# A change to a kernel

A Trainium2 kernel in Tile. Each change is traced through the code before it is run; then its result is given, and at the end why.

## The inputs

From the reference program:

~~~python
kernel_name = 'mk_conv_seq_d1_conv_nhwc128_f3ea0d'
~~~

The reference program's inputs, by name, type and shape:

~~~text
x: float32 [2, 256, 128, 128]
L0_conv_ln_t_w: float32 [128]
L0_conv_ln_t_b: float32 [128]
L0_conv_t_wi: float32 [384, 128]
L0_conv_t_bi: float32 [384]
L0_conv_t_wo: float32 [128, 128]
L0_conv_t_bo: float32 [128]
L0_conv_ln_f_w: float32 [128]
L0_conv_ln_f_b: float32 [128]
L0_conv_f_wi: float32 [384, 128]
L0_conv_f_bi: float32 [384]
L0_conv_f_wo: float32 [128, 128]
L0_conv_f_bo: float32 [128]
L0_conv_ln_n_w: float32 [128]
L0_conv_ln_n_b: float32 [128]
L0_conv_w1: float32 [512, 128]
L0_conv_b1: float32 [512]
L0_conv_w2: float32 [128, 512]
L0_conv_b2: float32 [128]
~~~

## The kernel

This version passes the check below. Parts that the changes do not touch are left out, as marked.

~~~python
import math
from contextlib import ExitStack
from functools import partial
import concourse.bass as bass
import concourse.tile as tile
from concourse import mybir
from concourse.masks import make_identity
from concourse._compat import with_exitstack
F32 = mybir.dt.float32
BF16 = mybir.dt.bfloat16
I32 = mybir.dt.int32
AF = mybir.ActivationFunctionType
ALU = mybir.AluOpType
AX = mybir.AxisListType
PSUM = bass.MemoryType.PSUM
DRAM = bass.MemoryType.DRAM
P = 128
H = 4
D = 32
# ... lines 20 to 22 left out
NT = 4
GA = 8
GB = 16
RUN = 32
TURNED = 4
SAFE = 30.0
# ... lines 29 to 34 stand in the diff
    pass
def load_constants(ctx, tc, x, t_wiT, t_woT, f_wiT, f_woT, w1T, w2T, cols, rows):
    nc = tc.nc
    B, T, FB, C = x.shape
    k = Consts()
    k.NI = w1T.shape[1] // P
    const = ctx.enter_context(tc.tile_pool(name="const", bufs=1))
# ... lines 42 to 44 left out
    def tokens(g, n, queues):
        for i in range(NT):
            f = i // (T // P) * NT + g
            queues[i % 2].dma_start(k.x0[rows_of(i), :, g : g + n], BoundedPath.of_times(x[0], i, slice(f, f + n)))
# ... lines 49 to 72 left out
    k.ones = const.tile([P, P], F32, name="ones")
# ... lines 74 to 81 left out
def shifted_path(tc, k, x, out):
    nc = tc.nc
    B, T, FB, C = x.shape
    NI = k.NI
    NC_T = T // P
    scale = 1.0 / math.sqrt(D)
    with ExitStack() as ctx:
        gconst = ctx.enter_context(tc.tile_pool(name="gconst", bufs=1))
        xpool = ctx.enter_context(tc.tile_pool(name="gx", bufs=3))
        work = ctx.enter_context(tc.tile_pool(name="gwork", bufs=3))
        small = ctx.enter_context(tc.tile_pool(name="gsmall", bufs=6))
        ps_s = ctx.enter_context(tc.tile_pool(name="gps_s", bufs=2, space=PSUM))
        ps = ctx.enter_context(tc.tile_pool(name="gps", bufs=4, space=PSUM))
# ... lines 95 to 98 left out
        for n in (0, 2):
            nc.gpsimd.affine_select(
                out=mask_t[:, n, :], in_=mask_t[:, n, :], compare_op=ALU.is_ge, fill=NEG, base=0,
                pattern=[[-1, P]], channel_multiplier=1,
# ... lines 103 to 105 left out
        for s in (1, -1):
            nc.gpsimd.affine_select(
                out=mask_f, in_=mask_f, compare_op=ALU.is_ge, fill=NEG, base=BAND,
                pattern=[[0, NT], [-s, P]], channel_multiplier=s,
# ... lines 110 to 117 left out
        def norm_transposed(src, w_col, b_col):
            stats = small.tile([P, NT, 6], F32, name="stats")
            mv = small.tile([P, NT, 2], F32, name="mv")
# ... lines 121 to 133 left out
            xnT = work.tile([P, NT * P], F32, name="xnT")
            nc.scalar.activation(xnT, xp, AF.Identity, bias=col(b_col), scale=col(w_col))
            return xnT
        def attention(src, dst, which, banks, mask, exp_after):
            c0 = 5 * which
            xnT = norm_transposed(src, c0, c0 + 1)
            wi, wo = k.wiT[which], k.woT[which]
            qp = ps.tile([P, NT * P], F32, name="qp", tag="ps")
            nc.tensor.matmul(qp, wi[:, 0:C], xnT, start=True, stop=True)
            qT = work.tile([P, NT * P], F32, name="qT")
            nc.scalar.activation(qT, qp, AF.Identity, bias=bqs[which], scale=scale)
            kp = ps.tile([P, NT * P], F32, name="kp", tag="ps")
            nc.tensor.matmul(kp, wi[:, C : 2 * C], xnT, start=True, stop=True)
            kT = work.tile([P, NT * P], F32, name="kT")
            nc.scalar.activation(kT, kp, AF.Identity, bias=col(c0 + 3), scale=1.0)
            vp = ps.tile([P, NT, C], F32, name="vp", tag="ps")
# ... lines 150 to 156 left out
            for bi, (rows_, _) in enumerate(banks):
                nb = sum(len(ks) for _, _, ks in rows_)
                nr = len(rows_)
                for hp in range(H // 2):
                    sp = ps_s.tile([P, 2, 512], F32, name="sp")
# ... lines 162 to 227 left out
            for bi, (_, cols_) in enumerate(banks):
                for c, (ki, n, m, qi) in enumerate(cols_):
                    first = c == 0 or qi >= cols_[c - 1][3] + cols_[c - 1][2]
# ... lines 231 to 237 left out
            oT = work.tile([P, NT * P], F32, name="oT")
            nc.scalar.activation(oT, op, AF.Identity, bias=col(c0 + 4), scale=1.0)
            yp = ps.tile([P, NT, C], F32, name="yp", tag="ps")
# ... lines 241 to 277 left out
        for b in range(B):
            x1v = k.x1[b].rearrange("t f c -> f t c")
            outv = out[b].rearrange("t f c -> f t c")
            for t0 in range(0, T, GB):
# ... lines 282 to 293 left out
                for g in range(0, GB, NT):
                    cur = x2[:, g : g + NT, :]
                    xnT = norm_transposed(lambda i: cur[:, i, :], 10, 11)
# ... lines 297 to 320 left out
class Group:
    four = None
    def __init__(self, path, src, dst, before=None, store=None):
        self.path, self.src, self.dst = path, src, dst
        self.before, self.store = before, store
# ... lines 326 to 328 left out
    def bias(self):
        pass
    def statistics(self):
        path, vector = self.path, self.path.vector
        self.mv = self.means()
# ... lines 334 to 336 left out
        for i in range(NT):
            vector.bn_aggr(self.mv[:, i, :], stats[:, i, :])
    def means(self):
        if self.four is None:
            return self.path.small.tile([P, NT, 2], F32, name="mv", bufs=16)
        if self is self.four.groups[0]:
            mvs = self.path.small.tile([P, NT * NT, 2], F32, name="mvs", bufs=3)
            self.four.mv = mvs[:, 0 : NT * len(self.four.groups)]
        return self.four.part(self.four.mv, self)
    def root(self):
        path, gpsimd = self.path, self.path.gpsimd
        self.rstd = path.small.tile([P, NT], F32, name="rstd", bufs=16)
        gpsimd.tensor_scalar(self.rstd, self.mv[:, :, 1], EPS, None, ALU.add)
        gpsimd.tensor_tensor(self.rstd, self.rstd, path.k.mhalf, ALU.pow)
    def root_by_scalar(self, to=None):
        path, n = self.path, self.mv.shape[1]
        ln = path.small.tile([P, n], F32, name=f"lnv{n}")
# ... lines 354 to 365 stand in the diff
        vector.scalar_tensor_tensor(t, self.mv[:, :, 1], EPS, y, ALU.add, ALU.mult)
        vector.scalar_tensor_tensor(t, t, -0.5, y, ALU.mult, ALU.mult)
        if n == NT:
            self.rstd = path.small.tile([P, NT], F32, name="rstd", bufs=16)
        else:
            self.rstd = path.small.tile([P, NT * NT], F32, name="rstds", bufs=3)[:, 0:n]
        vector.scalar_tensor_tensor(self.rstd, t, 1.5, y, ALU.add, ALU.mult)
    def normalize(self):
        path, vector = self.path, self.path.vector
        row = D + 1
        run = 5 * row
        xh = path.work.tile([P, NT * run], F32, name="xh", bufs=2)
        self.xh = xh.rearrange("p (t c w) -> p c t w", t=NT, w=row)[:, 0:H, :, 0:D]
        for i in range(NT):
            a = i == NT - 1
            to = i * run - a * row
            vector.tensor_scalar(
                xh[:, to : to + run].rearrange("p (c w) -> p c w", w=row)[:, :, 0:D], self.src(i, a * D),
                self.mv[:, i, 0:1], self.rstd[:, i : i + 1], ALU.subtract, ALU.mult,
            )
    def turn(self):
        path = self.path
        z = path.work.tile([P, H, P], F32, name="z", bufs=2)
# ... lines 389 to 394 left out
    def fetch(self):
        path = self.path
        self.xnT = path.work.tile([P, NT * P], F32, name="xnT")
        path.sync.dma_start(self.xnT, self.turned.rearrange("c a i x -> (c a) (i x)"))
    def normalize_flat(self):
        path = self.path
        self.xh = path.work.tile([P, NT, P], F32, name="xh", bufs=2)
        for i in range(NT):
            path.vector.tensor_scalar(
                self.xh[:, i], self.src()[:, i], self.mv[:, i, 0:1], self.rstd[:, i : i + 1], ALU.subtract, ALU.mult
            )
    def turn_by_tensor(self, bank, engine):
        path = self.path
        self.turned = path.bank([P, NT, NT, D], "turn", bank)
        for i in range(NT):
            path.tensor.matmul(
                self.turned[:, i].rearrange("p i q -> p (i q)"), self.xh[:, i], path.k.ident, start=True, stop=True
            )
        self.xnT = path.work.tile([P, NT * P], F32, name="xnT")
        to = self.xnT.rearrange("p (i t q) -> p t i q", i=NT, q=D)
        (engine.copy if engine is path.scalar else engine.tensor_copy)(to, self.turned)
    def first_half(self):
        pass
    def first_function(self):
        pass
    def first_mask(self):
        pass
    def second_half(self):
        pass
    def second_function(self):
# ... lines 425 to 431 stand in the diff
    def take_key(self):
        pass
    def values(self):
        pass
    def take_values(self):
        pass
    def weigh(self):
        pass
    def invert(self):
        pass
    def divide(self):
        pass
    def output(self):
        pass
    def finish(self):
        pass
class Four(Group):
    def __init__(self, path, groups):
        self.path, self.groups = path, groups
        for group in groups:
            group.four = self
    def part(self, tile, group):
        i = self.groups.index(group) * NT
        return tile[:, i : i + NT]
    def refine(self):
        super().refine()
        for group in self.groups:
# ... lines 459 to 477 stand in the diff
        path.scalar.activation(self.qT, self.qp, AF.Identity, bias=path.k.bq[self.which], scale=1.0)
    def take_key(self):
        path = self.path
        self.kT = path.work.tile([P, NT * P], F32, name="kT")
        path.scalar.copy(self.kT, self.kp)
    def values(self):
        path = self.path
# ... lines 485 to 491 stand in the diff
        path.scalar.copy(self.v, self.vp)
    def invert(self):
        path = self.path
        ln = path.work.tile([P, NT * P], F32, name="ln", bufs=2)
        path.scalar.activation(ln, self.rp, AF.Ln)
        self.r0 = path.work.tile([P, NT * P], F32, name="r0", bufs=2)
        path.scalar.activation(self.r0, ln, AF.Exp, scale=-1.0)
    def invert_exactly(self):
# ... lines 500 to 506 stand in the diff
            u = path.work.tile([P, NT * P], F32, name="u", bufs=2)
            vector.tensor_tensor(by_rows(u), by_tile(self.op), by_tile(self.r), ALU.mult)
            vector.tensor_scalar(self.oT, u, -1.0, None, ALU.mult)
            return
# ... lines 511 to 544 stand in the diff
        for s in range(2):
# ... lines 546 to 621 stand in the diff
    by_vector = 1
    def scores(self, heads):
        path = self.path
        self.sp = {h: path.bank([P, NT * P], "sp") for h in heads}
        for i in range(NT):
            for e in range(2):
                keys = slice(e * HALF, (e + 1) * HALF)
                a = i * P + e * (HALF - BAND)
                q = slice(a, a + HALF + BAND)
                for h in heads:
                    r = rows_of(h)
                    path.tensor.matmul(
                        self.sp[h][keys, q], self.kT[r, i * P + e * HALF : i * P + (e + 1) * HALF], self.qT[r, q],
                        start=True, stop=True,
                    )
    def first_function(self):
        path = self.path
        for h in range(H - self.by_vector, H):
            sp = self.sp[h].rearrange("p (i q) -> p i q", i=NT)
            path.vector.scalar_tensor_tensor(
                sp, sp, LIMIT, path.band.unsqueeze(1).to_broadcast([P, NT, P]), ALU.min, ALU.add
            )
        for h in range(H):
            path.scalar.activation(self.p[:, h].rearrange("p i q -> p (i q)"), self.sp[h], AF.Exp)
    def first_mask(self):
        path = self.path
        for h in range(H - self.by_vector):
            blk = self.p[:, h]
            for s in (1, -1):
                path.gpsimd.affine_select(
                    out=blk, in_=blk, compare_op=ALU.is_ge, fill=path.zero, base=BAND,
                    pattern=[[0, NT], [-s, P]], channel_multiplier=s,
# ... lines 654 to 658 left out
        path = self.path
        path.held = {name: path.turn_of_bank() for name in self.follow}
        self.rp = path.bank([P, NT * P], "rp")
# ... lines 662 to 672 left out
class FeedForward(Group):
    last = False
    def bias(self):
        path = self.path
# ... lines 677 to 680 left out
        path = self.path
# ... lines 682 to 685 left out
        path = self.path
# ... lines 687 to 701 left out
    def weigh(self):
        path, NI = self.path, self.path.k.NI
# ... lines 704 to 709 left out
        order = [(i, j) for i in range(NT) for j in range(NI)]
        if self.last:
            order[:2 * NI] = sorted(order[:2 * NI], key=lambda ij: ij[1] == NI - 1)
        for i, j in order:
            product(
# ... lines 715 to 717 left out
    def divide(self):
        if self.last:
            for i in range(NT):
                dst = self.dst()[:, i]
                self.path.vector.tensor_tensor(dst, self.zps[i], dst, ALU.add)
                self.path.store_column(i)
        else:
            self.path.vector.tensor_tensor(self.dst(), self.zp, self.dst(), ALU.add)
        self.store()
# ... lines 727 to 732 left out
            return self.tc.keep_in_program_order(emit(*args, **kwargs))
        return pinned
class BoundedPath:
    def __init__(self, ctx, tc, k):
        self.tc, self.nc, self.k = tc, tc.nc, k
# ... lines 738 to 750 stand in the diff
        k.wf, k.bq, k.wn, k.orow = [], [], [], []
        self.dram = ctx.enter_context(tc.tile_pool(name="turns", bufs=3, space=DRAM))
        self.zero = 0.0
        self.once = once = ctx.enter_context(tc.tile_pool(name="once", bufs=1))
# ... lines 755 to 760 stand in the diff
            tc.nc.gpsimd.affine_select(
# ... lines 762 to 769 stand in the diff
        if len(shape) == 2:
            return flat
        names = "abc"[: len(shape) - 1]
        sizes = dict(zip(names, shape[1:]))
        return flat.rearrange(f"p ({' '.join(names)}) -> p {' '.join(names)}", **sizes)
    @staticmethod
    def of_times(ap, i, f):
        o = ap.shape[0] // P
        return ap.rearrange("(o t q) f c -> o q t f c", o=o, q=D)[i % o][:, :, f]
    @staticmethod
    def of_bands(ap, a, n):
        return ap[a : a + n].rearrange("t (m q) c -> q (t m) c", q=D)
# ... lines 782 to 790 left out
    def longer(quad, i, a):
        return quad.rearrange("p s t c -> p (s t c)")[:, i * P - a : (i + 1) * P + D - a]
    def groups(self, x, out):
        nc, k = self.nc, self.k
        B, T, FB, C = x.shape
# ... lines 796 to 823 left out
        for b in range(B):
            for r0 in range(0, T, RUN):
                run = []
                for t0 in range(r0, r0 + RUN, GB):
# ... lines 828 to 836 left out
                    def store(g, t0=t0, b=b, held=held):
# ... lines 838 to 841 left out
                        for i in range(NT if (g + 1) % n == 0 else 0):
                            self.sync.dma_start(
                                self.of_bands(out[b], t0 + NT * i + g + 1 - n, n),
                                held["res"][rows_of(i), g + 1 - n : g + 1].rearrange("q g t c -> q (g t) c"),
                            )
                    def store_column(m, t0=t0, b=b, held=held):
                        to = out[b][t0 : t0 + GB].rearrange("(i g) (m q) c -> g m i q c", g=NT, q=D)
# ... lines 849 to 851 left out
                    def part(name, g, i=None, a=0, held=held):
                        if name == "res" and name not in held:
                            self.quad(held, "res", 2)
                        if i is not None:
                            return self.longer(held[name], g * NT + i, a)
                        return held[name][:, g]
                    run += [(g, part, load, store) for g in range(NT)]
                for g, part, load, _ in run:
                    yield OverBands(self, partial(part, "x", g), partial(part, "x2", g), partial(load, g))
                for g, part, _, store in run:
# ... lines 862 to 868 stand in the diff
            )
    def fold(self, a, engine):
        k, C = self.k, P
        wf = self.once.tile([P, 3 * C], F32, name=f"wf{a}")
        col = k.cols[:, 5 * a : 5 * a + 1]
        engine.tensor_scalar(wf[:, 0:C], k.wiT[a][:, 0:C], col, 1.0 / math.sqrt(D), ALU.mult, ALU.mult)
        engine.tensor_scalar(wf[:, C : 3 * C], k.wiT[a][:, C : 3 * C], col, None, ALU.mult)
        k.wf.append(wf)
    def fold_products(self, a, bank):
        k, C = self.k, P
        self.bp = bank[:, 0:2]
        for j in range(2):
            self.tensor.matmul(
                self.bp[:, j : j + 1], k.wiT[a][:, 2 * j * C : (2 * j + 1) * C], k.cols[:, 5 * a + 1 : 5 * a + 2],
                start=True, stop=True,
            )
    def fold_bias(self, a):
        k = self.k
        bq = self.once.tile([P, 1], F32, name=f"bq{a}")
        self.vector.tensor_scalar(
            bq, self.bp[:, 0:1], k.cols[:, 5 * a + 2 : 5 * a + 3], 1.0 / math.sqrt(D), ALU.add, ALU.mult
        )
        k.bq.append(bq)
# ... lines 892 to 895 left out
    def fold_row(self, a):
# ... lines 897 to 900 left out
        self.gpsimd.tensor_scalar(row, k.ones, self.bv, None, ALU.mult)
        k.orow.append(row)
    def fold_output(self, bank):
        self.op = self.halves(bank)[:, 0]
        for a in range(2):
            self.tensor.matmul(self.op[:, a], self.k.orow[a], self.k.woT[a], start=True, stop=True)
    def add_rows(self):
        self.vector.tensor_tensor(self.orow, self.op, self.k.rows[:, 0:2, :], ALU.add)
    def fold_back(self, a, engine):
        k = self.k
        wn = self.once.tile([P, P], F32, name=f"wn{a}")
        engine.tensor_scalar(wn, k.woT[a], -1.0, None, ALU.mult)
        k.wn.append(wn)
    def halves(self, bank):
# ... lines 915 to 921 stand in the diff
        brp = self.squares[0:1, 1]
        for a in range(2):
            self.tensor.matmul(brp[:, a], k.bq[a], k.ident, start=True, stop=True)
        self.br = self.once.tile([1, 2, P], F32, name="br")
# ... lines 926 to 932 stand in the diff
        for a in range(2):
            self.tensor.matmul(self.gq[a], self.br[:, a], self.br[:, a], start=False, stop=True)
    def take_squares(self):
        self.gs = self.once.tile([P, 2, 2, P], F32, name="gs")
        self.scalar.copy(self.gs[:, 0], self.squares[:, 0])
        for a in range(2):
            self.scalar.copy(self.gs[:, 1, a], self.gq[a])
    def test(self, a):
        k, vector, C = self.k, self.vector, P
        gk, gq = self.gs[:, 0, a], self.gs[:, 1, a]
        vector.tensor_tensor(gk, gq, gk, ALU.mult)
        for h in range(H):
            r = rows_of(h)
            vector.tensor_reduce(self.tests[r, 3 * a : 3 * a + 1], gk[r, r], AX.X, ALU.add)
        waste = self.small.tile([P, P], F32, name="waste", bufs=1)
        for j, w in ((1, k.wf[a][:, 2 * C : 3 * C]), (2, k.woT[a])):
            self.scalar.activation(waste, w, AF.Square, accum_out=self.tests[:, 3 * a + j : 3 * a + j + 1])
    def verdict(self):
        vector, C = self.vector, P
        tp = self.bank([P, 6], "tp")
        self.tensor.matmul(tp, self.k.ones, self.tests, start=True, stop=True)
# ... lines 954 to 965 left out
    def fold_hidden(self, bank):
        k = self.k
        b1p = self.ps[bank][:, BANK - k.NI :]
        for j in range(k.NI):
            self.tensor.matmul(
                b1p[:, j : j + 1], k.w1T[:, j * P : (j + 1) * P], k.cols[:, 11:12], start=True, stop=True
            )
        k.b1 = self.once.tile([P, k.NI], F32, name="b1")
        self.vector.tensor_tensor(k.b1, b1p, k.cols[:, 12 : 12 + k.NI], ALU.add)
    def fold_first(self, half):
        k, n = self.k, self.k.NI * P // 2
        if half == 0:
            k.w1f = self.once.tile([P, k.NI * P], F32, name="w1f")
        c = slice(half * n, (half + 1) * n)
        self.gpsimd.tensor_scalar(k.w1f[:, c], k.w1T[:, c], k.cols[:, 10:11], None, ALU.mult)
    def start(self, groups):
        first, second, third, fourth, fifth = groups[:5]
# ... lines 983 to 1003 stand in the diff
        first.take_values()
        second.refine()
        second.normalize_flat()
        self.fold_back(0, self.gpsimd)
        self.fold(1, self.gpsimd)
        self.fold_back(1, self.gpsimd)
        self.fold_row(0)
        third.statistics()
# ... lines 1012 to 1018 stand in the diff
        self.k.load_w1T()
        Attention.place = dict(qp=b["b3"], kp=b["b1"], vp0=b["b0"], vp1=b["b2"])
        first.first_weights(first.early)
        first.first_weights(first.late)
        self.fold_value(1)
        fourth.statistics()
# ... lines 1025 to 1031 stand in the diff
        second.values()
# ... lines 1033 to 1044 stand in the diff
            if 0 <= n < len(groups):
                for name in names:
                    getattr(groups[n], name)()
        def at(n, kind):
            return 0 <= n < len(groups) and isinstance(groups[n], kind)
        def do_at(n, kind, *names):
            if at(n, kind):
                do(n, *names)
        for i in range(len(groups) - 2):
            if at(i, OverBands) and at(i + 1, OverBands):
                groups[i].follow = ("yp", "qp")
        run0 = [i for i in range(len(groups)) if at(i, OverBands)][: RUN // NT]
        times = range(3 * NT, run0[-1] + 1)
        fours = {i + NT - 1: Four(self, groups[i : i + NT]) for i in times[::NT]}
        sets = [Four(self, groups[i:j]) for i, j in ((5, 8), (8, 10), (10, 12))]
        A, k = RUN // NT, self.k
        early = [i for i in range(3, len(groups)) if at(i, FeedForward) and at(i - 3, OverBands)]
        def statistics_of_feed(n):
            if n + 5 in early:
                do(n + 5, "statistics")
            if at(n + 4, FeedForward) and n + 4 not in early:
                do(n + 4, "statistics", "root")
        groups[-1].last = True
        ff = [i for i in range(len(groups)) if at(i, FeedForward)][2:]
        self.start(groups)
        for n in range(len(groups) + 2):
            feeds = [at(n - 2 + i, FeedForward) for i in range(5)]
            bands = [at(n - 2 + i, OverBands) for i in range(5)]
            turn = feeds[2] and bands[1]
            old, new = (groups[i] if at(i, OverTime) else None for i in (n, n + 1))
            if bands[2] and feeds[1]:
                self.scalar.preload_act_table_set(EXP_SET)
            if n + 4 in early:
                do(n + 4, "root")
            do(n, "first_half", "first_function", "first_mask")
            if n == 0:
                do(3, "normalize_flat")
            if 2 < n < 6:
                do(n + 6, "statistics")
            if n + 2 * NT in times:
                do(n + 2 * NT, "statistics")
# ... lines 1086 to 1096 stand in the diff
                    self.vector.memset(groups[2 * NT].src()[n * HALF :, 0, 0:1], 0.0)
                    do(2 * NT + 2 * n, "load")
# ... lines 1099 to 1128 stand in the diff
                do(12, "load")
                do(13, "load")
            if n + 3 >= TURNED:
                do_at(n + 3, OverTime, "fetch")
            do_at(n + 2, (OverBands, FeedForward), "fetch")
            if n == 3:
                k.late_rows()
            if n == 5:
                k.late_weights()
            for i in {0: (), 1: (), 2: (14, 15), 3: (16, 17)}.get(n, (n + 14,)):
                do(i, "load")
# ... lines 1140 to 1165 stand in the diff
                do(8, "statistics")
            if bands[2] or turn:
                statistics_of_feed(n)
            if not turn:
                do(n, "second_half", "second_function")
            if n in run0:
                do(n, "bias")
            if not bands[2] and old is None:
                do_at(n, FeedForward, "bias")
                do_at(n + A, OverBands, "bias")
                if at(n - 1, FeedForward) and at(n - 2, OverBands):
# ... lines 1177 to 1186 stand in the diff
                if n == ff[i]:
                    self.test(i)
            if n == ff[3]:
                self.verdict()
            do_at(n, OverTime, "bias")
            if new is not None:
                new.mask_first()
            if not bands[2] and not turn and old is None:
# ... lines 1195 to 1202 stand in the diff
        path.run(x, out)
        return path.bounded
@with_exitstack
def conv_seq_kernel(
    ctx: ExitStack,
    tc: tile.TileContext,
# ... lines 1209 to 1218 left out
):
    k = load_constants(ctx, tc, x, t_wiT, t_woT, f_wiT, f_woT, w1T, w2T, cols, rows)
# ... lines 1221 to 1223 left out
def kernel(**inputs):
# ... lines 1225 to 1228 left out
    C = a["x"].shape[-1]
    columns = []
# ... lines 1231 to 1246 left out
    args = [
        nc.dram_tensor(k, v.shape, mybir.dt.from_np(v.dtype), kind="ExternalInput").ap()
        for k, v in arrays.items()
    ]
    args.append(nc.dram_tensor("out", a["x"].shape, F32, kind="ExternalOutput").ap())
# ... lines 1252 to 1255 left out
~~~

## The check

Each version is built for the chip and then run in the instruction-level simulator with its race detector on. The run must end, and the outputs must be finite and agree with the reference within bounds. A version can fail by a data race, a semaphore race, a deadlock, NaN or inf, wrong values, a read of memory that it has not written, or a refusal by the build. The simulator fills memory that was never written with NaN and refuses most reads of bytes that still belong to an earlier tile. Tile gives a tile its slot at its first write; tiles of one tag take their slots in the order in which the code first writes them, while other ready work may be reordered; a deadlock over slots is found when the kernel is built.

## Change 1, to the kernel above

~~~diff
--- before.py
+++ after.py
@@ -29,6 +29,8 @@
 LIMIT = 60.0
 BANK = 512
 HALF = P // 2
+FIRST = 4 * P - HALF
+SECOND = P + HALF
 LARGE = 1e20
 EXP_SET = "natural_log_exp_and_others"
 class Consts:
@@ -354,12 +356,9 @@
         path.scalar.activation(ln, self.mv[:, :, 1], AF.Ln, bias=path.eps)
         self.root0 = path.small.tile([P, n], F32, name="root0") if to is None else to
         path.scalar.activation(self.root0, ln, AF.Exp, scale=-0.5)
-    def root_in_spare(self):
-        path = self.path
-        self.root_by_scalar(path.ps[path.banks["b2"]][:, BANK - self.mv.shape[1] :])
-    def root_in_bank(self):
-        path = self.path
-        self.root_by_scalar(path.ps[path.banks["b2"]][:, 0 : self.mv.shape[1]])
+    def root_in_spare(self, bank):
+        path = self.path
+        self.root_by_scalar(path.ps[path.banks[bank]][:, BANK - self.mv.shape[1] :])
     def refine(self):
         path, vector, y, n = self.path, self.path.vector, self.root0, self.mv.shape[1]
         t = path.small.tile([P, n], F32, name=f"vy{n}")
@@ -425,7 +424,9 @@
         pass
     def second_mask(self):
         pass
-    def queries_keys(self):
+    def queries(self):
+        pass
+    def keys(self):
         pass
     def take_query(self):
         pass
@@ -459,19 +460,20 @@
             group.rstd = self.part(self.rstd, group)
 class Attention(Group):
     which = None
-    swapped = ()
+    columns = D
     place = {}
     def bias(self):
         self.path.gpsimd.tensor_tensor(
             self.dst(), self.src(), self.path.k.orow[self.which].unsqueeze(1).to_broadcast([P, NT, P]), ALU.add
         )
-    def queries_keys(self):
-        path = self.path
-        wf = path.k.wf[self.which]
+    def queries(self):
+        path = self.path
         self.qp = path.bank([P, NT * P], "qp", self.place.get("qp", path.held.pop("qp", None)))
-        product(path, self.qp, wf[:, 0:P], self.xnT)
+        product(path, self.qp, path.k.wf[self.which][:, 0:P], self.xnT, self.columns)
+    def keys(self):
+        path = self.path
         self.kp = path.bank([P, NT * P], "kp", self.place.get("kp"))
-        product(path, self.kp, wf[:, P : 2 * P], self.xnT)
+        product(path, self.kp, path.k.wf[self.which][:, P : 2 * P], self.xnT, self.columns)
     def take_query(self):
         path = self.path
         self.qT = path.work.tile([P, NT * P], F32, name="qT")
@@ -485,7 +487,7 @@
         wv = path.k.wf[self.which][:, 2 * P : 3 * P]
         self.vp = path.bank([P, NT, P], "vp", self.place.get("vp"))
         for i in range(NT):
-            product(path, self.vp[:, i], self.xnT[:, i * P : (i + 1) * P], wv, turn=2 if i in self.swapped else 0)
+            product(path, self.vp[:, i], self.xnT[:, i * P : (i + 1) * P], wv)
     def take_values(self):
         path = self.path
         self.v = path.work.tile([P, NT, P], F32, name="v", bufs=4)
@@ -500,7 +502,7 @@
         self.r0 = None
         self.r = self.path.work.tile([P, NT * P], F32, name="ln", bufs=2)
         self.path.vector.reciprocal(self.r, self.rp)
-    def divide(self):
+    def divide(self, between=None):
         path, vector = self.path, self.path.vector
         if self.r0 is None:
             self.oT = path.work.tile([P, NT * P], F32, name="oT", bufs=2)
@@ -511,34 +513,40 @@
         vector.tensor_tensor(self.rp, self.rp, self.r0, ALU.mult)
         u = path.work.tile([P, NT * P], F32, name="u", bufs=2)
         vector.scalar_tensor_tensor(u, self.rp, 2.0, self.r0, ALU.subtract, ALU.mult)
+        if between is not None:
+            between()
         self.oT = path.work.tile([P, NT * P], F32, name="oT", bufs=2)
         vector.tensor_tensor(by_rows(self.oT), by_tile(self.op), by_tile(u), ALU.mult)
     def output(self):
         path = self.path
         self.yp = path.bank([P, NT, P], "yp", self.place.get("yp", path.held.pop("yp", None)))
         for i in range(NT):
-            product(path, self.yp[:, i], self.oT[:, i * P : (i + 1) * P], path.k.wn[self.which])
+            product(path, self.yp[:, i], self.oT[:, i * P : (i + 1) * P], path.k.wn[self.which], self.columns)
     def finish(self):
         self.path.vector.tensor_tensor(self.dst(), self.yp, self.dst(), ALU.add)
         if self.store is not None:
             self.store()
 def rows_of(h):
     return slice(h * D, (h + 1) * D)
-def product(path, out, weights, x, start=True, stop=True, turn=0):
-    for c in range(P // D):
-        path.tensor.matmul(out[rows_of(c)], weights[:, rows_of((c + turn) % NT)], x, start=start, stop=stop)
+def half(s):
+    return slice(s * HALF, (s + 1) * HALF)
+def product(path, out, weights, x, columns=D, start=True, stop=True):
+    for c in range(0, P, columns):
+        path.tensor.matmul(out[c : c + columns], weights[:, c : c + columns], x, start=start, stop=stop)
 class OverTime(Attention):
     which = 0
-    swapped = (1, 3)
-    early, late = (1, 2), (0, 3)
+    columns = HALF
+    early, late = (1, 2), (3, 0)
     def values(self):
         path = self.path
         wv = path.k.wf[self.which][:, 2 * P : 3 * P]
-        self.vp = [path.bank([P, 2, P], "vp", self.place.get(f"vp{s}")) for s in range(2)]
-        for i in range(NT):
-            product(
-                path, self.vp[i // 2][:, i % 2], self.xnT[:, i * P : (i + 1) * P], wv, turn=2 if i in self.swapped else 0
-            )
+        self.vp = [path.bank([P, 2, P], "vp", self.place.get(f"vp{i}")) for i in range(2)]
+        for b in range(NT):
+            for s in range(2):
+                a = 2 * s * P + b * HALF
+                path.tensor.matmul(
+                    self.vp[b // 2][half(s), b % 2], self.xnT[:, a : a + HALF], wv, start=True, stop=True
+                )
     def take_values(self):
         path = self.path
         self.v = path.work.tile([P, NT, P], F32, name="v", bufs=4)
@@ -546,76 +554,84 @@
             path.scalar.copy(self.v[:, 2 * s : 2 * s + 2], self.vp[s])
     def first_tiles(self):
         path = self.path
-        self.p0 = path.work.tile([P, 2, H, 2 * P], F32, name="p0", tag="p", bufs=3)
-        self.s0 = {h: path.bank([P, 2, 2 * P], "sp", path.banks[f"a{h}"]) for h in range(H)}
+        tile_ = path.work.tile([P, H, NT, P], F32, name="p0", tag="p", bufs=3)
+        self.p0 = tile_.rearrange("p h i q -> p h (i q)")
+        self.s0 = {h: path.bank([P, FIRST], "sp", path.banks[f"a{h}"]) for h in range(H)}
     def second_tiles(self):
         path = self.path
-        self.p1 = path.work.tile([P, 2, H, 2, P], F32, name="p1", tag="h", bufs=2)
-        self.s1 = {h: path.bank([P, 2, P], "sp", path.banks[f"b{h}"]) for h in range(H)}
-    def first_scores(self, h, s, e):
-        r, a = rows_of(h), 2 * s * P
+        flat = path.work.tile([P, H, NT * P], F32, name="p1", tag="h", bufs=2).rearrange("p h q -> p (h q)")
+        parts, a = [], 0
+        for n in (2 * P, P, HALF):
+            parts.append(flat[:, a : a + H * n].rearrange("p (h q) -> p h q", h=H))
+            a += H * n
+        self.p1, self.folded, self.spare = parts
+        self.s1 = {h: path.bank([P, SECOND], "sp", path.banks[f"b{h}"]) for h in range(H)}
+    def block(self, b):
+        return (0, 2 * P, 0, P)[b], 2 * P - b * HALF
+    def scores(self, b, h, s):
+        sp, r = (self.s1 if b // 2 else self.s0)[h], rows_of(h)
+        a, n = self.block(b)
+        t = 2 * s * P + b * HALF
         self.path.tensor.matmul(
-            self.s0[h][e : e + HALF, s, e:], self.kT[r, a + e : a + e + HALF], self.qT[r, a + e : a + 2 * P],
-            start=True, stop=True,
-        )
-    def second_scores(self, h, s, e):
-        r, a, q = rows_of(h), (2 * s + 1) * P, P - HALF - e
-        self.path.tensor.matmul(
-            self.s1[h][e : e + HALF, s, q:], self.kT[r, a + q : a + q + HALF], self.qT[r, a + q : a + P],
-            start=True, stop=True,
+            sp[half(s), a : a + n], self.kT[r, t : t + HALF], self.qT[r, t : t + n], start=True, stop=True
         )
     def first_weights(self, heads):
         for h in heads:
-            self.path.scalar.activation(self.p0[:, :, h], self.s0[h], AF.Exp)
+            self.path.scalar.activation(self.p0[:, h, 0:FIRST], self.s0[h], AF.Exp)
     def second_weights(self, heads):
         for h in heads:
-            self.path.scalar.activation(self.p1[:, :, h, 0], self.s1[h], AF.Exp)
-    def mask(self, blk, base=0):
-        path = self.path
-        path.gpsimd.affine_select(
-            out=blk, in_=blk, compare_op=ALU.is_ge, fill=path.zero, base=base,
-            pattern=[[0, 2], [0, H], [1, blk.shape[-1]]], channel_multiplier=-1,
-        )
+            self.path.scalar.activation(self.p1[:, h, 0:SECOND], self.s1[h], AF.Exp)
+    def mask(self, p, n):
+        path = self.path
+        for s in range(2):
+            blk = p[half(s)].rearrange("p h (b q) -> p (h b) q", q=n)[:, :, 0:HALF]
+            path.gpsimd.affine_select(
+                out=blk, in_=blk, compare_op=ALU.is_ge, fill=path.zero, base=0,
+                pattern=[[0, 2 * H], [1, HALF]], channel_multiplier=-1,
+            )
     def mask_first(self):
-        self.mask(self.p0[:, :, :, 0:P])
+        self.mask(self.p0, 2 * P)
     def mask_second(self):
-        self.mask(self.p1[0:HALF, :, :, 0], -HALF)
-        self.mask(self.p1[HALF:P, :, :, 0, 0:HALF])
-    def add(self, s):
-        self.path.gpsimd.tensor_tensor(self.p1[:, s, :, 1], self.p1[:, s, :, 0], self.p0[:, s, :, P : 2 * P], ALU.add)
+        self.mask(self.p1, P)
+    def add(self):
+        add = self.path.gpsimd.tensor_tensor
+        late = self.folded[:, :, HALF:P]
+        add(self.folded, self.p0[:, :, P : 2 * P], self.p1[:, :, 0:P], ALU.add)
+        add(self.spare, self.p0[:, :, FIRST - HALF : FIRST], self.p1[:, :, P:SECOND], ALU.add)
+        add(late, late, self.spare, ALU.add)
     def weigh(self):
         path, v = self.path, self.v
-        rp = path.bank([P, 2, 2, P], "rp", self.place.get("rp"))
-        for n in range(2):
-            for h in range(H):
-                w = self.p1[:, :, h, 1] if n else self.p0[:, :, h, 0:P]
-                path.tensor.matmul(rp[rows_of(h), :, n], path.k.ones[:, 0:D], w, start=True, stop=True)
-        op = path.bank([P, 2, 2 * P], "op", self.place.get("op"))
-        for s in range(2):
-            for h in range(H):
-                r = rows_of(h)
-                path.tensor.matmul(op[r, s, :], v[:, 2 * s, r], self.p0[:, s, h], start=True, stop=False)
-            for h in range(H):
-                r = rows_of(h)
+        self.rp, self.op = path.wide
+        tiles = [(h, s) for s in range(2) for h in range(H)]
+        for p, a, at in ((self.p0, 0, 0), (self.folded, 0, P), (self.p0, 2 * P, HALF)):
+            for h, s in tiles:
+                q = 2 * s * P + at
                 path.tensor.matmul(
-                    op[r, s, P : 2 * P], v[:, 2 * s + 1, r], self.p1[:, s, h, 0], start=False, stop=True
+                    self.rp[rows_of(h), q : q + P], path.k.ones[half(s), 0:D], p[half(s), h, a : a + P],
+                    start=at == 0, stop=at == HALF,
                 )
-        self.op = op.rearrange("p s q -> p (s q)")
-        self.rp = rp.rearrange("p s n q -> p (s n q)")
+        for b in range(NT):
+            p = (self.p0, self.p1)[b // 2]
+            a, n = self.block(b)
+            for h, s in tiles:
+                r, q = rows_of(h), 2 * s * P + b * HALF
+                path.tensor.matmul(
+                    self.op[r, q : q + n], v[half(s), b, r], p[half(s), h, a : a + n], start=b == 0, stop=b == NT - 1
+                )
 TIME_ORDER = """
-    s310 s301 s011 s000 s300 s010 s001 f110 f201 f200 f111 f301 f101 f310 f000 f211
-    f210 f100 f001 s111 f010 s311 s201 f300 f311 s211 f011 s100 s210 s101 s110 s200
+    030 031 200 201 210 211 220 221 300 301 310 311 320 321 010 011 020 021
+    000 001 130 131 110 111 120 121 100 101 230 231 330 331
 """.split()
 def time_scores(old, new):
     if new is not None:
         new.first_tiles()
     if old is not None:
         old.second_tiles()
-    for kind, h, s, e in TIME_ORDER:
-        if kind == "s" and old is not None:
-            old.second_scores(int(h), int(s), int(e) * HALF)
-        if kind == "f" and new is not None:
-            new.first_scores(int(h), int(s), int(e) * HALF)
+    for order in TIME_ORDER:
+        b, h, s = map(int, order)
+        group = old if b // 2 else new
+        if group is not None:
+            group.scores(b, h, s)
 class OverBands(Attention):
     which = 1
     follow = ("yp",)
@@ -738,13 +754,9 @@
         self.xpool = ctx.enter_context(tc.tile_pool(name="xpool", bufs=3))
         self.work = ctx.enter_context(tc.tile_pool(name="work", bufs=3))
         self.small = ctx.enter_context(tc.tile_pool(name="small", bufs=6))
-        ps = ctx.enter_context(tc.tile_pool(name="ps", bufs=1, space=PSUM))
-        pairs = [ps.tile([P, 2 * BANK], F32, name=f"bank{i}", tag=f"bank{i}") for i in range(4)]
-        self.ps = [pairs[i // 2][:, i % 2 * BANK : (i % 2 + 1) * BANK] for i in range(8)]
-        self.next_bank = 0
         self.inputs = 0
         self.held = {}
-        self.banks = dict(zip(("a1", "a2", "b0", "b3", "a0", "a3", "b1", "b2"), range(8)))
+        self.banks = dict(zip(("b0", "b3", "b1", "b2", "a1", "a2", "a0", "a3"), range(8)))
         self.tensor, self.vector = InOrder(tc, tc.nc.tensor), InOrder(tc, tc.nc.vector)
         self.scalar, self.gpsimd = InOrder(tc, tc.nc.scalar), InOrder(tc, tc.nc.gpsimd)
         self.sync = InOrder(tc, tc.nc.sync)
@@ -755,6 +767,17 @@
         self.tests = once.tile([P, 6], F32, name="tests")
         self.eps = once.tile([P, 1], F32, name="eps")
         tc.nc.vector.memset(self.eps, EPS)
+        self.ps = [None] * 8
+        self.rotation = [0, 1, 6, 7]
+        self.next_bank = 0
+        self.single_banks(ctx, "ps", self.rotation)
+        self.pairs = ctx.enter_context(ExitStack())
+        pool = self.pairs.enter_context(tc.tile_pool(name="pairs", bufs=1, space=PSUM))
+        self.wide = []
+        for i in (2, 4):
+            pair = pool.tile([P, 2 * BANK], F32, name=f"pair{i}", tag=f"pair{i}")
+            self.ps[i : i + 2] = pair[:, 0:BANK], pair[:, BANK : 2 * BANK]
+            self.wide.append(pair[:, BANK // 2 : BANK // 2 + BANK])
         self.band = once.tile([P, P], F32, name="band")
         tc.nc.gpsimd.memset(self.band, 0.0)
         for s in (1, -1):
@@ -762,8 +785,18 @@
                 out=self.band, in_=self.band, compare_op=ALU.is_ge, fill=-1e30, base=BAND,
                 pattern=[[-s, P]], channel_multiplier=s,
             )
+    def single_banks(self, ctx, name, banks):
+        pool = ctx.enter_context(self.tc.tile_pool(name=name, bufs=1, space=PSUM))
+        for i in banks:
+            self.ps[i] = pool.tile([P, BANK], F32, name=f"bank{i}", tag=f"bank{i}")
+    def split_pairs(self):
+        self.pairs.close()
+        self.single_banks(self.pairs, "rest", range(2, 6))
+        self.rotation = [0, 1, 6, 7, 2, 3, 4, 5]
+        self.next_bank = 0
     def turn_of_bank(self):
-        i, self.next_bank = self.next_bank, (self.next_bank + 1) % 8
+        i = self.rotation[self.next_bank]
+        self.next_bank = (self.next_bank + 1) % len(self.rotation)
         return i
     def bank(self, shape, name, i=None):
         flat = self.ps[self.turn_of_bank() if i is None else i][:, 0 : math.prod(shape[1:])]
@@ -862,7 +895,7 @@
                     yield FeedForward(self, partial(part, "x2", g), partial(part, "res", g), None, partial(store, g))
     def warm(self, banks):
         for i in banks:
-            n = 3 if i in (0, 1, 4, 5) else 2
+            n = 3 if i >= 4 else 2
             bank = self.bank([P, n, P], "warm", i)
             self.tensor.matmul(
                 bank, self.k.ones, self.k.ident.unsqueeze(1).to_broadcast([P, n, P]), start=True, stop=True
@@ -915,7 +948,7 @@
         return bank.rearrange("p (u a q) -> p u a q", u=2, q=P)
     def square_keys(self):
         k, C = self.k, P
-        self.squares = self.halves(self.ps[self.banks["b1"]])
+        self.squares = self.halves(self.ps[self.banks["a0"]])
         for a in range(2):
             wk = k.wf[a][:, C : 2 * C]
             self.tensor.matmul(self.squares[:, 0, a], wk, wk, start=True, stop=True)
@@ -926,7 +959,7 @@
         self.scalar.copy(self.br, brp)
     def square_queries(self):
         k, C = self.k, P
-        self.gq = [self.halves(self.ps[self.banks["a2"]])[:, 1, 0], self.squares[:, 1, 1]]
+        self.gq = [self.halves(self.ps[self.banks["a3"]])[:, 1, 0], self.squares[:, 1, 1]]
         for a in range(2):
             wq = k.wf[a][:, 0:C]
             self.tensor.matmul(self.gq[a], wq, wq, start=True, stop=False)
@@ -983,21 +1016,22 @@
         b = self.banks
         for group in groups[: 2 * NT]:
             group.load()
-        self.warm((0, 1, 5, 2))
+        self.warm((4, 5, 7, 0))
         first.statistics()
         self.fold(0, self.vector)
         first.root_by_scalar()
         first.refine()
         first.normalize_flat()
-        first.turn_by_tensor(4, self.scalar)
-        self.fold_products(0, self.ps[0])
-        self.warm((7,))
+        first.turn_by_tensor(b["a0"], self.scalar)
+        self.fold_products(0, self.ps[b["a3"]])
+        self.warm((b["b2"],))
         second.statistics()
         self.fold_bias(0)
         second.root_by_scalar()
         self.fold_value(0)
-        Attention.place = dict(qp=2, kp=3, vp0=6, vp1=7)
-        first.queries_keys()
+        Attention.place = dict(qp=b["b0"], kp=b["b3"], vp0=b["b1"], vp1=b["b2"])
+        first.queries()
+        first.keys()
         first.take_query()
         first.take_key()
         first.values()
@@ -1012,7 +1046,7 @@
         third.root()
         time_scores(None, first)
         second.turn_by_tensor(b["b0"], self.vector)
-        self.fold_products(1, self.ps[7])
+        self.fold_products(1, self.ps[b["b2"]])
         self.fold_bias(1)
         self.vector.memset(self.k.rows[:, 0, 0:1], 0.0)
         self.k.early_rows()
@@ -1025,7 +1059,8 @@
         fourth.root()
         self.fold_row(1)
         first.mask_first()
-        second.queries_keys()
+        second.queries()
+        second.keys()
         second.take_query()
         second.take_key()
         third.normalize_flat()
@@ -1033,12 +1068,6 @@
         second.take_values()
         fifth.statistics()
         fifth.root()
-        self.hand_banks_on()
-    def hand_banks_on(self):
-        b = self.banks
-        self.banks = dict(
-            a1=b["b3"], a2=b["a2"], b0=b["a0"], b3=b["a3"], a0=b["a1"], a3=b["b1"], b1=b["b0"], b2=b["b2"]
-        )
     def run(self, x, out):
         groups = list(self.groups(x, out))
         def do(n, *names):
@@ -1086,11 +1115,13 @@
             if old is not None or new is not None:
                 time_scores(old, new)
                 b = self.banks
-                Attention.place = dict(yp=b["b0"], rp=b["b3"], op=b["a1"], qp=b["a2"], kp=b["b1"], vp0=b["b0"], vp1=b["b2"])
+                Attention.place = dict(yp=b["b3"], qp=b["b0"], kp=b["b0"], vp0=b["a3"], vp1=b["a0"])
+                if new is None:
+                    Attention.place.update(kp=b["a0"], vp=b["a3"])
             else:
                 Attention.place = {}
             if old is not None:
-                old.second_weights(old.late)
+                old.second_weights((0, 1, 2))
                 if n + 2 < TURNED:
                     groups[n + 2].turn_by_tensor(b["b0"], self.vector)
                 if n < 2:
@@ -1099,30 +1130,18 @@
                     do(2 * NT + 2 * n + 1, "load")
                 if n == 0:
                     do(5, "statistics")
-                    self.fold_output(self.ps[b["b3"]])
-                    self.fold_hidden(b["b3"])
+                    self.fold_output(self.ps[b["b1"]])
+                    self.fold_hidden(b["b1"])
                     self.add_rows()
                 if n == run0[0] - 1:
-                    self.square_queries()
-                do(n - 2, "output")
+                    self.square_keys()
             if new is not None:
-                new.first_weights(new.early[:1])
-            if old is not None:
-                old.second_weights(old.early)
-                old.mask_second()
-                old.add(0)
-                old.add(1)
-            if new is not None:
-                new.first_weights(new.early[1:])
+                new.first_weights(new.early)
             if n == 1:
-                sets[0].root_in_spare()
+                sets[0].root_in_spare("b3")
                 sets[0].refine()
-            if n in (3, 5):
-                sets[n // 2].root_in_bank()
-            if n + 2 * NT in fours:
-                fours[n + 2 * NT].root_in_bank()
-            if n == run0[0] - 1:
-                self.take_squares()
+            if old is not None and n + 2 >= TURNED:
+                do_at(n + 2, OverTime, "queries", "take_query")
             if turn:
                 do(n, "second_half", "second_function")
             if n == 2:
@@ -1140,26 +1159,40 @@
             do_at(n + 3, (OverBands, FeedForward), "normalize", "turn")
             if n != 1:
                 do_at(n + 4, OverTime, "normalize", "turn")
-            if old is not None:
-                do(n - 2, "finish")
             if n == 0:
                 do(6, "statistics")
                 do(7, "statistics")
-            if n in (3, 5):
-                sets[n // 2].refine()
-            if n + 2 * NT in fours:
-                fours[n + 2 * NT].refine()
             if not bands[2] and not turn:
                 statistics_of_feed(n)
             do(n - 1, "weigh")
             do(n - 1, "invert_exactly" if turn else "invert")
+            if n == run0[0] - 1:
+                self.square_queries()
+                self.take_squares()
+            if old is not None:
+                old.second_weights((3,))
+                old.mask_second()
+                old.add()
             if new is not None:
                 new.first_weights(new.late)
+            roots = sets[n // 2] if n in (3, 5) else fours.get(n + 2 * NT)
+            if roots is not None:
+                roots.root_in_spare("a0")
             if bands[2] or turn:
                 do(n - 2, "output", "finish")
             if n == len(groups):
                 self.bounded = self.nc.values_load(self.flag[0:1, 0:1], min_val=0, max_val=1)
-            do(n - 1, "divide")
+            if old is not None:
+                if n + 2 < TURNED:
+                    do_at(n + 2, OverTime, "queries", "take_query")
+                do_at(n + 2, OverTime, "keys", "take_key")
+                do(n - 2, "output")
+            if roots is not None:
+                groups[n - 1].divide(roots.refine)
+            else:
+                do(n - 1, "divide")
+            if old is not None:
+                do(n - 2, "finish")
             if n == 1:
                 do(5, "normalize", "turn")
             if n == 2:
@@ -1177,10 +1210,7 @@
                     do_at(n + A - 1, OverBands, "statistics", "root")
                 if not turn:
                     do_at(n + A, OverBands, "statistics", "root")
-            do_at(n + 2, OverTime, "queries_keys", "take_query", "take_key")
-            do_at(n + 1, OverBands, "queries_keys", "take_query", "take_key")
-            if n == run0[0] - 2:
-                self.square_keys()
+            do_at(n + 1, OverBands, "queries", "keys", "take_query", "take_key")
             if n in run0[3:5]:
                 self.fold_first(n - run0[3])
             for i in range(2):
@@ -1195,8 +1225,8 @@
                 do(n - 2, "output", "finish")
             do_at(n + 2, OverTime, "values", "take_values")
             do_at(n + 1, OverBands, "values", "take_values")
-            if old is not None or new is not None:
-                self.hand_banks_on()
+            if n == run0[0]:
+                self.split_pairs()
 def bounded_path(tc, k, x, out):
     with ExitStack() as ctx:
         path = BoundedPath(ctx, tc, k)
~~~

### Trace

1. Hunks in order.
   - `FIRST`=448 and `SECOND`=192 are added.
   - `root_in_spare(bank)` replaces both root placers and uses the last n columns of a bank.
   - `queries_keys` splits into `queries` and `keys`. `product` gains `columns` and loses `turn`.
   - `divide` gains `between`.
   - OverTime is rebuilt in 64-key blocks: `values`, tags "p" and "h", `scores`, `mask`, `add`, `weigh`, `TIME_ORDER`.
   - PSUM becomes four single banks (0, 1, 6, 7) plus two pairs (2-3, 4-5), with `wide` views and `split_pairs`.
   - Bank numbers move in `warm`, the squares and `start`. `run` is reordered, and `hand_banks_on` goes.

2. Scores. `block` gives (0,256), (256,192), (0,128), (128,64) for b=0..3. Blocks 0 and 1 fill columns 0..447 and blocks 2 and 3 fill 0..191, so every read column needs both s halves. `TIME_ORDER` has 18+14=32 entries, eight (h,s) for each b. Hence `s0[h]` in 0:448 and `s1[h]` in 0:192 are written on all 128 partitions before Exp. The second start=True only clears bits, and the Trainium skill's PSUM page says data stays. Each head owns a bank, so a bank sees one row tile. This closes.

3. Does `mask` touch unwritten bytes? p0 is [P,4,512]; q=256 gives starts 0 and 256, 64 wide. p1 is [P,4,256]; q=128 gives 0 and 128. All lie below 448 and 192. The base is 0 per half, comparing query q with key p at the same time offset, which is causal. The tails 448:512 and 192:256 are never read: the largest p0 read ends at 448 and the largest p1 read at 192. The carve in `second_tiles` is 4*(256+128+64)=1792 of 2048 floats.

4. Denominator.
   - `folded` is block 0 queries 128..255 plus block 2 queries 128..255.
   - `spare` is p0[384:448] (block 1, queries 192..255) plus p1[128:192] (block 3, the same queries), added to `late`.
   - `weigh` sums p0[0:128] at 0, folded at 128, and p0[256:384] (block 1, queries 64..191) at 64.
   - Query 200 gets blocks 0, 2, 1, 3. Query 150 gets 0, 2, 1. Query 100 gets 0, 1. Query 10 gets 0. No term is lost or doubled.

5. Accumulation. Is start=False at `at`=P a stale add? `wide` is `pair[:, 256:768]`: s=0 is in the lower bank's columns 256..511 and s=1 in the upper bank's 0..255. The at=0 matmul of each (h,s) clears that bank and quadrant, so the at=128 write meets clear bits and overwrites; 64..191 then adds. The skill's PSUM page gives exactly this behaviour. `op` starts with b=0 over all 256 columns, and later blocks add to 64..255, 128..255 and 192..255. No matmul crosses a bank.

6. Could two row tiles meet in one bank? K=64 at partitions 0 or 64 picks the row tile, and s also picks the bank, so no. Operands match: `ones[half(s)]`, `p[half(s)]` and `v[half(s), b]` start on the same partition. `values` puts time 2sP+64b in `v[half(s), b]`, and `take_values` copies vp[0] to b=0,1 and vp[1] to b=2,3.

7. Bank liveness, middle trip n=4. b0,b3,b1,b2,a1,a2,a0,a3 = 0..7. `time_scores` writes b for group 4 and a for group 5. `second_weights((0,1,2))` empties 0, 2, 3; `first_weights((1,2))` empties 4, 5. Group 6's qp takes 0 and is copied. `weigh` of group 3 then fills 2-3 and 4-5. Banks 1, 7, 6 are emptied next. kp takes 0, yp takes 1, and vp takes 7 and 6. `divide`, `finish`, `take_key` and `take_values` read all before trip 5. Each overwrite follows its reader in program order, so Tile has a dependency to turn into a wait.

8. First trips. `start` puts first's vp in 2, 3 and turns second in 0 after first's qp was copied. second uses 1, 2, 0, 3, after bp in bank 3 was read by `fold_bias(1)`. At n=0, group 2 turns in bank 0 and only afterwards calls `queries`; `n + 2 < TURNED` and its complement select one call each. `fold_output` in bank 2 follows `second_weights` of head 1.

9. Roots. Sizes 12, 8, 8 and 16 put root0 at column 496 or later, above 448. At n=3, `roots` is sets[1], and groups 8 and 9 are normalized from trip 4, after `refine` inside `divide`. At n=7, fours[15] serves group 12 at trip 8. Would `divide(roots.refine)` reach a class without the parameter, or return early at `r0 is None`? The last key is at most run0[-1], so n is at most run0[-1]-8=run0[0]-1, and groups[n-1] is OverTime. `turn` is false there, so `invert` sets r0. vp1 or kp overwrites a0 only later.

10. Hand-over. At n=run0[0]-1 `new` is None, so squares use free 6 and 7; `take_squares` reads them before root0, kp=a0 and vp=a3 write. The two accumulating gq groups lie in different banks, so neither start clears the other. At n=run0[0], rotation is over 0, 1, 6, 7: four sp, then yp, qp, kp, vp, each with its reader emitted in that trip. `weigh` and `divide` of the last OverTime use `wide` and precede `split_pairs`. The later `output` of that group reads oT in SBUF.

11. Does `split_pairs` exceed PSUM? `pairs` frees four banks and "rest" takes four: 4+4=8. No printed line reads a pair view afterwards. The `self.pairs` stack is reopened inside `ctx` and unwinds before ps.

12. Slots. p0 has bufs=3 with groups n-1, n, n+1 live; p1 has bufs=2 with n-1 and n. Both match in size at 8 KiB. qT holds n, n+1, n+2 of 3; v holds four of 4; oT's earlier user `output(n-2)` now precedes `divide(n-1)`. The `product` call in FeedForward has its arguments left out; a positional start would be misread, but nothing printed shows one.

13. Forecast: no fault follows from the printed lines. The riskiest access is the start=False write of `folded` into columns not yet written in the group. The start=True write at `at == 0` in the same bank and quadrant closes it. The residual risk lies in closing and reopening a PSUM pool mid-kernel.

Verdict before the run: it passes the check (chance of passing: 77 in 100).

### Result

The version passed the check. It also gave the right result on a Trainium2 chip.

## Why change 1 passed

A near version read memory that it had not written, or went out of bounds:

~~~text
RuntimeError: Attempt to read data for psum tensor bank2_22441 (id: 7) accessed memory that's potentially conflicting with
  - pair2_123 (line 778, id: 5)
~~~

From that version to this one:

~~~diff
--- before.py
+++ after.py
@@ -793,5 +793,5 @@
         self.pairs.close()
         self.single_banks(self.pairs, "rest", range(2, 6))
-        self.rotation = [2, 3, 4, 5, 0, 1, 6, 7]
+        self.rotation = [0, 1, 6, 7, 2, 3, 4, 5]
         self.next_bank = 0
     def turn_of_bank(self):
~~~

The easiest place to break is the first use of the new "rest" banks after `split_pairs`. OverBands `scores` writes only `sp[h][keys, q]`, with q of `HALF + BAND` columns per 64-key half. Corners of each 128-column block stay unwritten if `BAND` (value not printed) is below 64. `first_function` nevertheless reads whole banks: `self.sp[h]` goes to `AF.Exp`. For the last head (`by_vector = 1`) a vector instruction reads the whole bank first and adds `path.band`; for the other heads `first_mask` hides the corner values after the Exp.

The rule, from the check and the message: most reads of bytes that still belong to an earlier tile are refused.

With `self.rotation = [0, 1, 6, 7, 2, 3, 4, 5]`, the next trip's four `sp` take 0, 1, 6, 7. Those tiles are never replaced, and earlier full 512-column products filled them: qp in 0, yp in 1, and, through `Attention.place.update(kp=b["a0"], vp=b["a3"])`, kp in 6 and vp in 7. Banks 2 and 3 go first to the held yp and qp, which write every column, and 4 to rp (its writes are left out).

The near version started with 2, 3, 4, 5, so the first `sp` landed in a new `bank2` whose corners still belonged to `pair2`. The message names exactly that pair; the reading instruction is likely that head's Exp.

The trace in hindsight. The forecast was right. Steps 2 to 6 close the rebuilt score, mask and sum code soundly, and step 10 correctly lists the eight bank turns at n=run0[0]. The gap is in steps 10 and 11: they check readers and bank count, but never ask whether a fresh bank is fully written before OverBands `scores` and its whole-bank Exp. Step 13 names the pool reopening only as residual risk and ranks the start=False write above it. The result settles the doubts over reopening the pool and over the FeedForward `product` call in step 12, which rested on left-out arguments.

To carry over. When a change re-creates PSUM tiles or reorders a bank rotation, find which tile first takes each new bank and whether it writes every byte that is later read; a partly written, masked score tile that is read whole needs a bank already filled under the same tile.
